# Latency reordering of the cross-attention pairs on TensorE, ScalarE and VectorE, with router work respread over the MoE chunks

A Trainium2 kernel in raw Bass, reviewed for correctness before it was run.

## The reference

~~~python
import numpy as np
import jax
import jax.numpy as jnp
def _softmax(x, axis=-1):
    return jax.nn.softmax(x, axis=axis)
def _gelu(x):
    return jax.nn.gelu(x, approximate=True)
def _silu(x):
    return jax.nn.silu(x)
def _sigmoid(x):
    return jax.nn.sigmoid(x)
def _layernorm(x, axis=-1, eps=1e-05):
    m = jnp.mean(x, axis=axis, keepdims=True)
    v = jnp.var(x, axis=axis, keepdims=True)
    return (x - m) / jnp.sqrt(v + eps)
def _scatter_add(tgt, idx, src, axis=0):
    return tgt.at[idx].add(src)
def _segment_sum(src, seg, n):
    return jax.ops.segment_sum(src, seg, n)
kernel_name = 'mk_flamingo_gated_d1_seqx_r8_0825c8'
def setup_inputs(seed: int=0):
    np.random.seed(seed)
    _w = jnp.asarray
    def _rec_inputs():
        import jax
        import jax.numpy as jnp
        _rk = jax.random.key(seed)
        x = -0.0003929 + 0.9999 * jax.random.normal(jax.random.fold_in(_rk, 1), (16, 64, 256), jnp.float32)
        _lenS = 64 - jax.random.randint(jax.random.fold_in(_rk, 7), (16,), 0, max(1, 64 // 4) + 1, jnp.int32)
        _lenS2 = 64 - jax.random.randint(jax.random.fold_in(_rk, 8), (16,), 0, max(1, 64 // 4) + 1, jnp.int32)
        _ctx_1024P = jax.random.normal(jax.random.fold_in(_rk, 11), (16, 16, 128), jnp.float32)
        _ctx_1024c = jax.random.dirichlet(jax.random.fold_in(_rk, 511), 0.3 * jnp.ones((16,), jnp.float32), (16, 64))
        _ctx_1024t = jnp.einsum('bsk,bkd->bsd', _ctx_1024c, _ctx_1024P)
        _ctx_1024t = _ctx_1024t * jax.lax.rsqrt(jnp.mean(jnp.square(_ctx_1024t)) + 1e-12) * 0.953939
        ctx_1024 = 0.000227908 + 0.99994 * (_ctx_1024t + 0.3 * jax.random.normal(jax.random.fold_in(_rk, 611), (16, 64, 128), jnp.float32))
        _g = jax.random.normal(jax.random.fold_in(_rk, 9001), (2, 1), jnp.float32)
        _g = jnp.sign(_g) * jnp.maximum(jnp.abs(_g), 1.0) + (_g == 0) * 1.0
        g_xattn = _g[0]
        g_ffn = _g[1]
        return (x, ctx_1024, g_xattn, g_ffn)
    x, ctx_1024, g_xattn, g_ffn = _rec_inputs()
    def _L0_xattn_setup():
        import jax, jax.numpy as jnp
        import numpy as np
        EPS = 1e-05
        def rmsnorm(x, g, eps=EPS):
            var = jnp.mean(jnp.square(x), axis=-1, keepdims=True)
            return x * jax.lax.rsqrt(var + eps) * g
        key = jax.random.key(seed)
        ks = jax.random.split(key, 8)
        B, Sq, Skv = (2, 512, 64)
        dim, cdim, H, D = (256, 128, 16, 128)
        inner = H * D
        s = lambda f: 1.0 / np.sqrt(f)
        return {'hidden_states': jax.random.normal(ks[0], (B, Sq, dim), jnp.float32), 'encoder_hidden_states': jax.random.normal(ks[1], (B, Skv, cdim), jnp.float32), 'Wq': jax.random.normal(ks[2], (dim, inner), jnp.float32) * s(dim), 'Wk': jax.random.normal(ks[3], (cdim, inner), jnp.float32) * s(cdim), 'Wv': jax.random.normal(ks[4], (cdim, inner), jnp.float32) * s(cdim), 'Wo': jax.random.normal(ks[5], (inner, dim), jnp.float32) * s(inner), 'gq': jnp.ones((D,), jnp.float32), 'gk': jnp.ones((D,), jnp.float32)}
    _L0_xattn_all = _L0_xattn_setup()
    _L0_xattn_in = {k: v for k, v in _L0_xattn_all.items() if k in ('Wq', 'Wk', 'Wv', 'Wo', 'gq', 'gk')}
    del _L0_xattn_all
    def _L0_ffn_setup():
        import jax, jax.numpy as jnp
        import numpy as np
        B, S, D = (2, 256, 256)
        H, HD = (16, 128)
        E, K, I = (16, 6, 176)
        SI = 352
        EPS = 1e-06
        def rmsnorm(x, w):
            v = jnp.mean(jnp.square(x), axis=-1, keepdims=True)
            return x * jax.lax.rsqrt(v + EPS) * w
        key = jax.random.key(seed)
        ks = jax.random.split(key, 14)
        s = 0.02
        return {'hidden_states': jax.random.normal(ks[0], (B, S, D), jnp.float32), 'ln1_w': jnp.ones((D,), jnp.float32), 'ln2_w': jnp.ones((D,), jnp.float32), 'wq': jax.random.normal(ks[1], (D, H * HD), jnp.float32) * s, 'wk': jax.random.normal(ks[2], (D, H * HD), jnp.float32) * s, 'wv': jax.random.normal(ks[3], (D, H * HD), jnp.float32) * s, 'wo': jax.random.normal(ks[4], (H * HD, D), jnp.float32) * s, 'gate_w': jax.random.normal(ks[5], (E, D), jnp.float32) * s, 'eg_w': jax.random.normal(ks[6], (E, I, D), jnp.float32) * s, 'eu_w': jax.random.normal(ks[7], (E, I, D), jnp.float32) * s, 'ed_w': jax.random.normal(ks[8], (E, D, I), jnp.float32) * s, 'sg_w': jax.random.normal(ks[9], (SI, D), jnp.float32) * s, 'su_w': jax.random.normal(ks[10], (SI, D), jnp.float32) * s, 'sd_w': jax.random.normal(ks[11], (D, SI), jnp.float32) * s}
    _L0_ffn_all = _L0_ffn_setup()
    _L0_ffn_in = {k: v for k, v in _L0_ffn_all.items() if k in ('ln1_w', 'ln2_w', 'wq', 'wk', 'wv', 'wo', 'gate_w', 'eg_w', 'eu_w', 'ed_w', 'sg_w', 'su_w', 'sd_w')}
    del _L0_ffn_all
    return {'x': x, 'ctx_1024': ctx_1024, 'g_xattn': g_xattn, 'g_ffn': g_ffn, 'L0_xattn_Wq': _L0_xattn_in['Wq'], 'L0_xattn_Wk': _L0_xattn_in['Wk'], 'L0_xattn_Wv': _L0_xattn_in['Wv'], 'L0_xattn_Wo': _L0_xattn_in['Wo'], 'L0_xattn_gq': _L0_xattn_in['gq'], 'L0_xattn_gk': _L0_xattn_in['gk'], 'L0_ffn_ln1_w': _L0_ffn_in['ln1_w'], 'L0_ffn_ln2_w': _L0_ffn_in['ln2_w'], 'L0_ffn_wq': _L0_ffn_in['wq'], 'L0_ffn_wk': _L0_ffn_in['wk'], 'L0_ffn_wv': _L0_ffn_in['wv'], 'L0_ffn_wo': _L0_ffn_in['wo'], 'L0_ffn_gate_w': _L0_ffn_in['gate_w'], 'L0_ffn_eg_w': _L0_ffn_in['eg_w'], 'L0_ffn_eu_w': _L0_ffn_in['eu_w'], 'L0_ffn_ed_w': _L0_ffn_in['ed_w'], 'L0_ffn_sg_w': _L0_ffn_in['sg_w'], 'L0_ffn_su_w': _L0_ffn_in['su_w'], 'L0_ffn_sd_w': _L0_ffn_in['sd_w']}
def reference(x, ctx_1024, g_xattn, g_ffn, L0_xattn_Wq, L0_xattn_Wk, L0_xattn_Wv, L0_xattn_Wo, L0_xattn_gq, L0_xattn_gk, L0_ffn_ln1_w, L0_ffn_ln2_w, L0_ffn_wq, L0_ffn_wk, L0_ffn_wv, L0_ffn_wo, L0_ffn_gate_w, L0_ffn_eg_w, L0_ffn_eu_w, L0_ffn_ed_w, L0_ffn_sg_w, L0_ffn_su_w, L0_ffn_sd_w):
    import jax
    import jax.numpy as jnp
    def _L0_xattn_ref(hidden_states, encoder_hidden_states, Wq, Wk, Wv, Wo, gq, gk):
        import jax, jax.numpy as jnp
        import numpy as np
        EPS = 1e-05
        def rmsnorm(x, g, eps=EPS):
            var = jnp.mean(jnp.square(x), axis=-1, keepdims=True)
            return x * jax.lax.rsqrt(var + eps) * g
        B, Sq, _ = hidden_states.shape
        Skv = encoder_hidden_states.shape[1]
        D = gq.shape[0]
        H = Wq.shape[1] // D
        scale = 1.0 / np.sqrt(D)
        q = (hidden_states @ Wq).reshape(B, Sq, H, D)
        k = (encoder_hidden_states @ Wk).reshape(B, Skv, H, D)
        v = (encoder_hidden_states @ Wv).reshape(B, Skv, H, D)
        q = rmsnorm(q, gq)
        k = rmsnorm(k, gk)
        scores = jnp.einsum('bqhd,bkhd->bhqk', q, k) * scale
        attn = jax.nn.softmax(scores, axis=-1)
        out = jnp.einsum('bhqk,bkhd->bqhd', attn, v)
        out = out.reshape(B, Sq, H * D)
        return out @ Wo
    def _L0_ffn_ref(hidden_states, ln1_w, ln2_w, wq, wk, wv, wo, gate_w, eg_w, eu_w, ed_w, sg_w, su_w, sd_w):
        import jax, jax.numpy as jnp
        import numpy as np
        B, S, D = (2, 256, 256)
        H, HD = (16, 128)
        E, K, I = (16, 6, 176)
        SI = 352
        EPS = 1e-06
        def rmsnorm(x, w):
            v = jnp.mean(jnp.square(x), axis=-1, keepdims=True)
            return x * jax.lax.rsqrt(v + EPS) * w
        b, s, d = hidden_states.shape
        x = hidden_states
        h = rmsnorm(x, ln1_w)
        q = (h @ wq).reshape(b, s, H, HD)
        k = (h @ wk).reshape(b, s, H, HD)
        v = (h @ wv).reshape(b, s, H, HD)
        scores = jnp.einsum('bqhd,bkhd->bhqk', q, k) / np.sqrt(HD).astype(np.float32)
        causal = jnp.tril(jnp.ones((s, s), bool))
        scores = jnp.where(causal, scores, jnp.float32(-1000000000.0))
        attn = jax.nn.softmax(scores, axis=-1)
        ao = jnp.einsum('bhqk,bkhd->bqhd', attn, v).reshape(b, s, H * HD) @ wo
        x = x + ao
        h = rmsnorm(x, ln2_w)
        t = h.reshape(-1, d)
        T = t.shape[0]
        logits = t @ gate_w.T
        probs = jax.nn.softmax(logits, axis=-1)
        topv, topi = jax.lax.top_k(probs, K)
        topv = topv / jnp.sum(topv, axis=-1, keepdims=True)
        cw = jnp.zeros((T, E), t.dtype).at[jnp.arange(T)[:, None], topi].add(topv)
        g = jnp.einsum('td,eid->eti', t, eg_w)
        u = jnp.einsum('td,eid->eti', t, eu_w)
        hh = jax.nn.silu(g) * u
        routed = jnp.einsum('eti,edi,te->td', hh, ed_w, cw)
        shared = jax.nn.silu(t @ sg_w.T) * (t @ su_w.T) @ sd_w.T
        out = x + (routed + shared).reshape(b, s, d)
        return out
    x = x + jnp.tanh(g_xattn[0]) * _L0_xattn_ref(_layernorm(x, axis=-1), ctx_1024, L0_xattn_Wq, L0_xattn_Wk, L0_xattn_Wv, L0_xattn_Wo, L0_xattn_gq, L0_xattn_gk)
    x = x + jnp.tanh(g_ffn[0]) * _L0_ffn_ref(_layernorm(x, axis=-1), L0_ffn_ln1_w, L0_ffn_ln2_w, L0_ffn_wq, L0_ffn_wk, L0_ffn_wv, L0_ffn_wo, L0_ffn_gate_w, L0_ffn_eg_w, L0_ffn_eu_w, L0_ffn_ed_w, L0_ffn_sg_w, L0_ffn_su_w, L0_ffn_sd_w)
    return x
_drawn_inputs = setup_inputs
def setup_inputs(seed=0):
    import zlib
    import numpy as np
    out = dict(_drawn_inputs(seed))
    spreads = {'L0_xattn_gq': (1.0, 0.2),
     'L0_xattn_gk': (1.0, 0.57),
     'L0_ffn_ln1_w': (1.0, 0.2),
     'L0_ffn_ln2_w': (1.0, 0.2)}
    factors = {}
    for name, (base, spread) in spreads.items():
        noise = np.random.default_rng([zlib.crc32(name.encode()), seed]).standard_normal(out[name].shape)
        drawn = base * np.exp(spread * noise) if base else spread * noise
        out[name] = jnp.asarray(drawn.astype(out[name].dtype))
    for name, factor in factors.items():
        out[name] = (out[name] * factor).astype(out[name].dtype)
    return out
~~~

## The kernel before

This version passed the check below.

Parts that the change does not touch are left out, as marked.

~~~python
from contextlib import ExitStack
import concourse.bass as bass
from concourse import mybir
F32 = mybir.dt.float32
F32R = mybir.dt.float32r
ALU = mybir.AluOpType
ACT = mybir.ActivationFunctionType
AX = mybir.AxisListType.X
P = 128
LN_EXP = "natural_log_exp_and_others"
SEQ = 64
HALVES = 2
class Counter:
    def __init__(self, sem):
        self.sem, self.n = sem, 0
    def mark(self, instruction):
        instruction.then_inc(self.sem, 1)
        self.n += 1
    def link(self, engine, instruction):
        self.mark(instruction)
        engine.wait_ge(self.sem, self.n)
class Unit:
# ... lines 23 to 54 left out
class Pair:
    def __init__(self, plan, kind, half, i):
# ... lines 57 to 62 left out
        self.needs_tokens, self.tokens_number = self.first, self.stage_number + 1
        self.deferred = kind == "a" and not (self.last and half == HALVES - 1)
        self.weighs_values = kind == "a" and half == 0
    def next(self):
        if not self.last:
            return Pair(self.plan, self.kind, self.half, self.i + 1)
        return self.plan.first_of(self.stage_number + 1)
    def prev(self):
        if not self.first:
            return Pair(self.plan, self.kind, self.half, self.i - 1)
        return self.plan.last_of(self.stage_number - 1) if self.stage_number else None
    def of(self, h):
        return 2 * (self.n - 1) + h + 1
class Plan:
    def __init__(self, stages, counts, straight, pieces):
        self.stages, self.counts, self.straight, self.pieces = stages, counts, straight, pieces
    def unit(self, stage_number, i):
        kind, half = self.stages[stage_number]
# ... lines 81 to 85 left out
    def piece(self, u, slot=0):
        if u.kind == "m" and not u.static:
            return None, None
        return self.pieces.get((u.kind, u.half, u.i, slot), (None, None))
    def run(self, engine, kind, half, body):
        if kind != "m":
            for i in range(self.counts[kind]):
                body(Pair(self, kind, half, i))
            return
        beside = [i for k, h, i, _ in self.pieces if (k, h) == (kind, half)]
        looped = (min(beside + [self.straight]) - 1) // 2
        body(Unit(self, kind, half, 0))
        with engine.Fori(0, looped) as j:
            body(Unit(self, kind, half, 1, j))
            body(Unit(self, kind, half, 2, j))
        for i in range(1 + 2 * looped, self.counts[kind]):
            body(Unit(self, kind, half, i))
def plan_of(heads, chunks, shared_chunks):
    pieces = {}
    pairs = heads // 2
    def beside_chunks(half, start, names, step):
        for n, name in enumerate(names.split()):
            pieces["m", half, start + n, 0] = (name, step)
    def beside_pairs(kind, half, step, **places):
        for name, (i, slot) in places.items():
            pieces[kind, half, i, slot] = (name, step)
    beside_pairs("a", 0, ("x", 1), stats=(pairs - 4, 0), norm=(pairs - 4, 1), turn=(pairs - 3, 0))
    for kind, half in (("a", 1), ("b", 0)):
        beside_pairs(kind, half, ("y", half != 1), stats=(2, 0), norm=(2, 1), sums=(3, 0), root=(3, 1), scale=(4, 0),
                     turn=(5, 0))
    beside_pairs("b", 1, ("t", 0), sums=(0, 1), root=(1, 0), scale=(1, 1), turn=(2, 0), logits=(3, 0), equals=(3, 1),
                 ties=(4, 0), better=(4, 1), ranks=(5, 0), best=(5, 1), weights=(6, 0), spread=(pairs - 1, 0))
    experts = "sums root scale turn logits equals ties better ranks best weights spread"
    beside_chunks(0, chunks - 14, experts, ("t", 1))
    beside_chunks(0, chunks - 2, "blend", ("t", 0))
    beside_chunks(1, chunks - shared_chunks - 1, "blend", ("t", 1))
    stages = [(kind, half) for kind in "abm" for half in range(HALVES)]
    return Plan(stages, {"a": pairs, "b": pairs, "m": chunks}, chunks - shared_chunks - 1, pieces)
def flamingo_layer(nc, x, ctx_t, ctx, head_a, head_b, pair_v, chunk_m, small, out, shared_units):
    TOK, D = x.shape
    H = head_a.shape[0]
    C = ctx_t.shape[0]
    CH = chunk_m.shape[0]
    E = 16
    SETUP = 8
    TOP = 6
    WARM_UP = 20
    SETTLE = 3
    HT = TOK // HALVES
    NT = HT // P
    KD = D // P
    SPB = P // SEQ
    NS = HT // SEQ
    SCALE = float(P) ** -0.5
    UNITS = 2 * P // E
    GROUPS = 2
    G = 2 * NT
    SHARED = -(-shared_units // P)
    assert C == P and D == 2 * P and HT == 512
    AQ, AK, AV, AO = 0, D, 0, C
    A1, A2 = D + P, C + D
    B1, B2 = 2 * D, D
    PAIR = 2 * P
    MG, MU = 0, D
    M1, M2 = 2 * D, D
    SM_GQ, SM_GK, SM_LN1, SM_LN2, SM_GX, SM_GF, SM_GATE = 0, 1, 2, 4, 6, 7, 8
    SM_ID = SM_GATE + KD * E
    SM_MASK = SM_ID + P
    SM_TIE = SM_MASK + SEQ
    SM_W = SM_TIE + E * E
    with ExitStack() as stack:
        def sb(name, shape, dt=F32):
            return stack.enter_context(nc.sbuf_tensor(name, shape, dt))
        def psum(name):
            return stack.enter_context(nc.psum_tensor(name, [P, 512], F32))
        def sem(name):
            return stack.enter_context(nc.semaphore(name))
# ... lines 163 to 216 left out
        rmax = sb("rmax", [P, 4, NT])
        pair1, pair2 = (a[:].rearrange("p h (a e f) -> p (h a) e f", e=E, f=E) for a in (sq_q, sq_k))
        cw = sb("cw", [P, NT, E, UNITS])
        acc = [psum("acc0"), psum("acc1")]
        bank_q, bank_k, bank_v = psum("bank_q"), psum("bank_k"), psum("bank_v")
        bank_s, bank_t, bank_p = psum("bank_s"), psum("bank_t"), psum("bank_p")
        ld_small, ld_ctx, ld_gates = sem("ld_small"), sem("ld_ctx"), sem("ld_gates")
        ld_ctxt = [sem(f"ld_ctxt{h}") for h in range(HALVES)]
# ... lines 225 to 235 left out
        A = stage_sems("a", "wq_hi wq_lo wk_hi wk_lo q_done k_done sq_q sq_k sq_k_hi sq_k_lo qt kt scores raw scaled max "
                       "sub exp sum inv norm t_done attn_t vo_done vo_hi vo_lo ssk_done ssq_done ln_q "
                       "ln_k r_k r_q pv_done pv_hi pv_lo wo_done")
        B = stage_sems("b", "wq_hi wq_lo wk_hi wk_lo wv_hi wv_lo wo_hi wo_lo q_done k_done v_done qt kt vs scores scaled "
                       "max sub exp sum inv norm t_done attn_t_lo attn_t pv_done pv_hi pv_lo wo_done")
        M = stage_sems("m", "wg_hi wg_lo wu_hi wu_lo wd_hi wd_lo g_done u_done silu weighted hh hh_hi hh_lo down")
# ... lines 242 to 255 left out
        down_part = sem("down_part")
        out_ready = sem("out_ready")
        def groups(ap):
            return ap.rearrange("p (g k) -> p g k", k=SEQ)
        def sequence_at(u, t, s):
            if u.kind == "a":
                return t * SPB + s
            return t // 2 * 4 + s * 2 + t % 2
        def by_tile(ap):
            return ap.rearrange("p (h n q) -> p h n q", h=2, q=SEQ)
        def by_row(ap, row):
            return ap.rearrange("p h (b r n) -> p h b r n", r=SPB, n=P)[:, :, :, row, :]
        stages = {"a": A, "b": B, "m": M}
        plan = plan_of(H, CH, SHARED)
        STAGES = plan.stages
        PREP = {(step, half): n for n, (step, half) in enumerate((s_, h_) for s_ in "xyt" for h_ in range(HALVES))}
        piece_at, run_units = plan.piece, plan.run
        def turn_banks(u):
            return (bank_t, bank_p) if u.kind == "a" else (bank_p, bank_s if u.kind == "b" else bank_t)
        def query_bank(u, h):
            return bank_v if u.kind == "a" and h else bank_q
        def value_bank(h):
            return (bank_p, bank_t)[h]
        def gate_bank(u):
            return (bank_q, bank_v)[u.parity]
        def up_bank(u):
            return (bank_k, bank_s)[u.parity]
        x_v = x.rearrange("(h t p) d -> h p t d", h=HALVES, p=P)
        out_v = out.rearrange("(h t p) d -> h p t d", h=HALVES, p=P)
        block = stack.enter_context(nc.Block())
        @block.sync
        def _(sp):
            def load_a1(u, h):
                sp.dma_start(raw_a1[h][:], head_a[2 * u.i + h, :, 0:A1]).then_inc(ld_a1[h], 16)
            def load_a2(u, h):
                sp.dma_start(raw_a2[h][:], head_a[2 * u.i + h, :, A1:A1 + A2]).then_inc(ld_a2[h], 16)
            def load_b1(u, h):
# ... lines 293 to 306 left out
            PAIRS = H // 2
# ... lines 308 to 310 left out
            for h in range(2):
                load_a1(a0, h)
                if not h:
                    sp.dma_start(sm[:], small).then_inc(ld_small, 16)
                    sp.dma_start(ctxt[:, 0:HT], ctx_t[:, 0:HT]).then_inc(ld_ctxt[0], 16)
# ... lines 316 to 376 left out
        def _(pe):
            def project(bank, w_hi, w_lo, m_hi, m_lo, chunks=KD):
                n = 0
                for k in range(chunks):
# ... lines 381 to 436 left out
            def project_queries(u, h):
# ... lines 438 to 442 left out
                pe.wait_ge(stage["wq_lo"], u.of(h))
                project(query_bank(u, h), wq_hi[h], wq_lo[h], tokens_hi(u), tokens_lo(u)).then_inc(stage["q_done"], 1)
            def project_keys(u, h):
                stage = stages[u.kind]
# ... lines 447 to 479 left out
            def norm_q(u):
                pe.wait_ge(A["sq_q"], u.of(1))
                pe.wait_ge(A["qt"], u.of(0))
                for h in range(2):
# ... lines 484 to 496 left out
            def scores(u):
# ... lines 498 to 508 left out
                last.then_inc(stage["scores"], 1)
            def turn_attn(u):
                stage = stages[u.kind]
                pe.wait_ge(stage["norm"], u.n)
# ... lines 513 to 535 left out
            def turn_tokens(step, banks):
                pe.wait_ge(tok_ready, PREP[step] + 1)
                for k, bank in enumerate(banks):
                    for t in range(NT):
                        last = nc.tensor.transpose(bank[:, t * P:(t + 1) * P], hn[:, t, k * P:(k + 1) * P], ident)
                    last.then_inc(pe_tr, 1)
            def prepare(u):
                piece, step = piece_at(u)
                if piece in ("turn", "logits", "spread") and u.kind == "b":
                    pe.wait_ge(B["scaled"], u.n)
                if piece == "turn":
                    turn_tokens(step, turn_banks(u))
                    return [(xt_lo_ready, KD * PREP[step] + k + 1) for k in range(KD)]
                if piece == "logits":
                    pe.wait_ge(xt_ready, step[1] + 1)
                    pe.wait_ge(xt_lo_ready, KD * (PREP[step] + 1))
# ... lines 552 to 557 left out
                    return [(xt_lo_ready, KD * (PREP[step] + 1)), (logits_sub, step[1] + 1)]
                if piece == "spread":
                    pe.wait_ge(cw_ready, step[1] + 1)
                    for g, bank in enumerate(turn_banks(u)):
                        experts = slice(g * E // GROUPS, (g + 1) * E // GROUPS)
                        for t in range(NT):
                            last = nc.tensor.transpose(bank[:, t * P:(t + 1) * P],
                                                       cw[:, t, experts, :].rearrange("p e n -> p (e n)"), ident)
                    last.then_inc(pe_cw, 1)
                    return [(unit_w_ready, step[1] + 1)]
                return []
            def release(held):
                for semaphore, value in held:
                    pe.wait_ge(semaphore, value)
            def cross_pair(u):
# ... lines 573 to 578 left out
                if nxt.kind == "a":
                    if prev and prev.weighs_values:
                        pe.wait_ge(A["vo_lo"], prev.n)
                    project_keys(nxt, 0)
                pe.wait_ge(A["ln_q"], u.n)
                project_queries(nxt, 0)
                project_keys(nxt, int(nxt.kind == "a"))
                if prev:
                    output(prev, 0)
                held = prepare(u)
                if nxt.kind == "a":
                    project_queries(nxt, 1)
                if prev:
                    output(prev, 1)
                if nxt.kind == "a":
                    if u.weighs_values:
                        value_out(u)
                    release(held[:1])
                    turn_attn(u)
                    release(held[1:])
                    if not prev:
                        pe.wait_ge(A["ln_k"], u.n)
                    norm_k(nxt)
                else:
                    project_queries(nxt, 1)
                    turn_attn(u)
                    project_values(nxt, False)
                    context_values(u)
                    project_keys(nxt, 1)
                    project_values(nxt, True)
            def self_pair(u):
                prev, nxt = u.prev(), u.next()
                scores(u)
                for h in range(2):
                    output(prev, h)
                held = prepare(u)
                if nxt.kind == "b":
                    project_queries(nxt, 0)
                    project_keys(nxt, 0)
                else:
                    project_gate(nxt)
                turn_attn(u)
                if nxt.kind == "b":
                    project_queries(nxt, 1)
                    project_values(nxt, False)
                else:
                    project_up(nxt)
                release(held[:1])
                for h in range(2):
                    head_values(u, h)
                if nxt.kind == "b":
                    project_keys(nxt, 1)
                    project_values(nxt, True)
                release(held[1:])
            def chunk(u):
                prev, nxt = u.prev(), u.next()
# ... lines 635 to 639 left out
                if nxt:
                    project_up(nxt)
                prepare(u)
                output_chunk(u)
            pe.wait_ge(setup_pool, SETUP)
            for _ in range(WARM_UP):
                nc.tensor.matmul(bank_s[:], zeros[:, 0:P], zeros[:], start=True, stop=True)
            pe.wait_ge(ld_small, 16)
            start = plan.first_of(0)
            turn_tokens(("x", 0), (bank_p, bank_t))
            project_keys(start, 0)
            for _ in range(SETTLE):
                nc.tensor.matmul(bank_s[:], zeros[:, 0:P], zeros[:], start=True, stop=True)
            project_keys(start, 1)
            for h in range(2):
# ... lines 655 to 660 left out
        def _(act_e):
            def rough_root(step):
                act_e.wait_ge(var_ready, PREP[step] + 1)
                act.link(act_e, nc.scalar.activation(st[:, 1, :], st[:, 0, :], ACT.Ln))
                nc.scalar.activation(st[:, 1, :], st[:, 1, :], ACT.Exp, scale=-0.5).then_inc(rough, 1)
            def mean_squares(source):
                for t in range(NT):
                    act.link(act_e, nc.scalar.activation(junk[:], source[:, t, :], ACT.Square, scale=float(D) ** -0.5,
                                                         accum_out=ms[:, t:t + 1]))
            def root_of_squares():
                act.link(act_e, nc.scalar.activation(st[:, 1, :], ms[:], ACT.Ln, bias=eps6[:, 0:1]))
                nc.scalar.activation(st[:, 1, :], st[:, 1, :], ACT.Exp, scale=-0.5).then_inc(rough, 1)
            def take_tokens(step, banks):
                kind, half = step
# ... lines 675 to 686 left out
                if kind == "t":
                    last.then_inc(xt_ready, 1)
            def prepare(u, slot=0):
                piece, step = piece_at(u, slot)
                if piece == "norm":
# ... lines 692 to 707 left out
                if piece == "spread":
# ... lines 709 to 711 left out
                    last.then_inc(unit_w_ready, 1)
            def square_q(u, h):
                act_e.wait_ge(A["q_done"], u.of(h))
                nc.scalar.activation(sq_q[:, h], query_bank(u, h)[:], ACT.Square, scale=SCALE).then_inc(A["sq_q"], 1)
            def take_k(u, h):
                stage = stages[u.kind]
                act_e.wait_ge(stage["k_done"], u.of(h))
                nc.scalar.activation(kt[:, h], bank_k[:], ACT.Copy).then_inc(stage["kt"], 1)
            def square_k(u, h, target, signal):
                act_e.wait_ge(A["kt"], u.of(h))
                nc.scalar.activation(target[:, h], kt[:, h], ACT.Square, scale=SCALE).then_inc(signal, 1)
            def take_v(u, second_tiles):
                act_e.wait_ge(B["v_done"], 2 * u.n - (not second_tiles))
                if u.n > 1:
                    act_e.wait_ge(B["pv_done"], u.of(1) - 2)
# ... lines 727 to 729 left out
            def log_q(u):
                act_e.wait_ge(A["ssq_done"], u.n)
                nc.scalar.activation(ln_q[:], bank_q[:, 0:G], ACT.Ln, bias=eps5[:, 0:1]).then_inc(A["ln_q"], 1)
            def log_k(u):
                act_e.wait_ge(A["ssk_done"], u.n)
                nc.scalar.activation(ln_k[:], groups(bank_p[:]), ACT.Ln, bias=eps5[:, 0:1]).then_inc(A["ln_k"], 1)
            def root_q(u):
                act_e.wait_ge(A["ln_q"], u.n)
                nc.scalar.activation(r_q[:], ln_q[:], ACT.Exp, scale=-0.5).then_inc(A["r_q"], 1)
            def root_k(u):
                act_e.wait_ge(A["ln_k"], u.n)
                nc.scalar.activation(r_k[:], ln_k[:], ACT.Exp, scale=-0.5).then_inc(A["r_k"], 1)
            def exponentials(u):
                stage = stages[u.kind]
                act_e.wait_ge(stage["sub"], u.n)
                nc.scalar.activation(ex[:], sc_sub[:], ACT.Exp).then_inc(stage["exp"], 1)
            def take_rows(u):
                act_e.wait_ge(A["t_done"], u.n)
                nc.scalar.activation(rows_t[:].rearrange("p n h q -> p h n q"), by_tile(bank_t[:]), ACT.Copy)\
                    .then_inc(A["attn_t"], 1)
            def take_turned(u):
                act_e.wait_ge(B["t_done"], u.n)
                for r, signal in ((0, B["attn_t_lo"]), (1, B["attn_t"])):
                    rows = slice(r * SEQ, (r + 1) * SEQ)
                    nc.scalar.activation(attn_t[rows, :, r, :], groups(bank_t[rows, :]), ACT.Copy).then_inc(signal, 1)
            def take_context_values(u):
                act_e.wait_ge(A["pv_done"], u.n)
# ... lines 757 to 766 left out
            def gate(u):
                act_e.wait_ge(M["g_done"], u.done())
                if not u.very_first:
                    act_e.wait_ge(M["weighted"], u.done(1))
                nc.scalar.activation(gs, gate_bank(u)[:], ACT.Silu).then_inc(M["silu"], 1)
            def split_hidden(u):
                if u.in_first_pair:
                    act_e.wait_ge(B["wo_done"], plan.last_of(u.stage_number - 1).of(u.i))
                else:
                    act_e.wait_ge(M["down"], u.done(2))
                for part, number in u.parts(HT):
                    act_e.wait_ge(M["hh"], number)
                    nc.scalar.activation(pv_hi[:, u.parity, part], hh[:, part], ACT.Copy).then_inc(M["hh_hi"], 1)
            def cross_pair(u):
                prev, nxt = u.prev(), u.next()
                root_k(u)
                log_q(u)
                root_q(u)
                if prev:
                    take_context_values(prev)
                take_k(nxt, 0)
                if nxt.kind == "a":
                    square_k(nxt, 0, sq_k, A["sq_k"])
                    square_k(nxt, 0, sq_k_hi, A["sq_k_hi"])
                    take_k(nxt, 1)
                exponentials(u)
                prepare(u)
                if nxt.kind == "a":
                    square_q(nxt, 0)
                    square_k(nxt, 1, sq_k, A["sq_k"])
                    square_k(nxt, 1, sq_k_hi, A["sq_k_hi"])
                    square_q(nxt, 1)
                    if u.weighs_values:
                        take_value_out(u)
                    if u.very_first:
                        split_context(1)
                    prepare(u, 1)
                take_rows(u)
                if nxt.kind == "a":
                    log_k(nxt)
                else:
                    take_v(nxt, False)
                    take_context_values(u)
                    take_k(nxt, 1)
            def self_pair(u):
                nxt = u.next()
                after = nxt.next()
                take_v(u, True)
                exponentials(u)
                prepare(u)
                if nxt.kind == "b":
                    take_k(nxt, 0)
                    if after.kind == "m":
                        split_up(after, nxt.of(0))
                take_turned(u)
                if nxt.kind == "m":
                    gate(nxt)
                prepare(u, 1)
                for h in range(2):
                    take_head_values(u, h)
# ... lines 827 to 836 left out
                act_e.wait_ge(ld_m2[u.parity], u.loads())
                nc.scalar.activation(wo_hi[u.parity][:], raw_m2[u.parity][:], ACT.Copy).then_inc(M["wd_hi"], 1)
            def split_up(u, used):
                act_e.wait_ge(B["k_done"] if u.in_first_pair else M["u_done"], used)
                act_e.wait_ge(ld_m1[u.parity], u.loads())
                nc.scalar.activation(wk_hi[u.parity][:], raw_m1[u.parity][:, MU:MU + D], ACT.Copy).then_inc(M["wu_hi"], 1)
            def chunk(u):
                nxt = u.next()
                after = nxt.next() if nxt else None
                if nxt:
                    gate(nxt)
                if u.very_first:
                    split_hidden(u)
                    split_down(u)
                if nxt:
                    split_down(nxt)
                if after:
                    split_up(after, u.done())
                if nxt:
                    split_hidden(nxt)
                prepare(u)
            def split_context(half):
                act_e.wait_ge(ld_ctxt[half], 16)
                toks = slice(half * HT, (half + 1) * HT)
                nc.scalar.activation(ctxt_hi[:, toks], ctxt[:, toks], ACT.Copy).then_inc(ctxt_hi_ready, 1)
            for t in range(1, NT, 2):
                act_e.dma_start(xs[:, 0, t], x_v[0, :, t]).then_inc(ld_x[0][t], 16)
            act_e.wait_ge(ld_gates, 16)
            nc.scalar.activation(tg[:], gates[:], ACT.Tanh).then_inc(setup_act, 1)
            act_e.preload_act_table_set(LN_EXP)
            act_e.wait_ge(setup_pool, SETUP)
            rough_root(("x", 0))
            split_context(0)
            act_e.wait_ge(setup_dve, 1)
            start = plan.first_of(0)
            take_tokens(("x", 0), (bank_p, bank_t))
            for h in range(2):
                take_k(start, h)
                square_k(start, h, sq_k, A["sq_k"])
                square_k(start, h, sq_k_hi, A["sq_k_hi"])
            for h in range(2):
                square_q(start, h)
            log_k(start)
            bodies = {"a": cross_pair, "b": self_pair, "m": chunk}
            for kind, half in STAGES:
# ... lines 882 to 885 left out
        def _(v):
# ... lines 887 to 900 left out
            others = rt[:, 2].unsqueeze(2).to_broadcast([P, NT, E, E])
            def prepare_piece(piece, step, u=None):
                if not piece:
                    return
                kind, half = step
# ... lines 906 to 944 left out
                if piece == "logits":
                    v.wait_ge(pe_gate, half + 1)
                    logits = turn_banks(u)[1][:, 0:NT * E].rearrange("p (t e) -> p t e", e=E)
                    link(nc.vector.tensor_reduce(rmax[:, 0, :], logits, AX, ALU.max))
                    nc.vector.tensor_tensor(rt[:, 0], logits, per_expert(rmax[:, 0, :]), ALU.subtract).then_inc(logits_sub, 1)
                if piece == "equals":
                    v.wait_ge(logits_exp, half + 1)
# ... lines 952 to 955 left out
                if piece == "ties":
                    tie = sm[:, SM_TIE:SM_TIE + E * E].rearrange("p (e f) -> p e f", f=E).unsqueeze(1)
                    link(nc.vector.tensor_tensor(pair1, pair1, tie.to_broadcast([P, NT, E, E]), ALU.mult))
                if piece == "better":
                    link(nc.vector.tensor_tensor(pair2, others, mine, ALU.is_gt))
                if piece == "ranks":
                    link(nc.vector.tensor_tensor(pair1, pair1, pair2, ALU.add))
                if piece == "best":
                    link(nc.vector.tensor_reduce(rt[:, 3], pair1, AX, ALU.add))
                    link(nc.vector.tensor_scalar(rt[:, 4], rt[:, 3], float(TOP), None, ALU.is_lt))
                    link(nc.vector.tensor_tensor(rt[:, 5], rt[:, 4], rt[:, 2], ALU.mult))
                if piece == "weights":
                    link(nc.vector.tensor_reduce(rmax[:, 3, :], rt[:, 5], AX, ALU.add))
                    link(nc.vector.reciprocal(rmax[:, 1, :], rmax[:, 3, :]))
# ... lines 970 to 983 left out
            def scale_scores(u):
                stage = stages[u.kind]
                found = groups(bank_s[:])
                if u.kind == "a":
                    v.wait_ge(A["r_k"], u.n)
# ... lines 989 to 998 left out
                v.wait_ge(stage["scaled"], u.n)
                nc.vector.tensor_reduce(sc_max[:], sc[:], AX, ALU.max).then_inc(stage["max"], 1)
            def subtract_max(u):
                stage = stages[u.kind]
                v.wait_ge(stage["max"], u.n)
                nc.vector.tensor_tensor(sc_sub[:], sc[:], sc_max[:].unsqueeze(2).to_broadcast([P, G, SEQ]),
                                        ALU.subtract).then_inc(stage["sub"], 1)
            def normalise(u):
                stage = stages[u.kind]
                v.wait_ge(stage["exp"], u.n)
                nc.vector.tensor_reduce(ex_sum[:], ex[:], AX, ALU.add).then_inc(stage["sum"], 1)
                v.wait_ge(stage["sum"], u.n)
                nc.vector.reciprocal(ex_inv[:], ex_sum[:]).then_inc(stage["inv"], 1)
                v.wait_ge(stage["inv"], u.n)
                nc.vector.tensor_tensor(attn[:], ex[:], ex_inv[:].unsqueeze(2).to_broadcast([P, G, SEQ]), ALU.mult)\
                    .then_inc(stage["norm"], 1)
            def take_q(u, h):
                if u.kind == "a":
                    v.wait_ge(A["sq_q"], u.of(h))
                    nc.vector.tensor_tensor(qt[:, h], query_bank(u, h)[:], gqk[:].to_broadcast([P, HT]), ALU.mult)\
                        .then_inc(A["qt"], 1)
                else:
                    v.wait_ge(B["q_done"], u.of(h))
                    nc.vector.tensor_copy(qt[:, h], query_bank(u, h)[:]).then_inc(B["qt"], 1)
            def split_queries(u, h, user):
                if user:
                    v.wait_ge(stages[user.kind]["q_done"], user.of(h))
                if u.kind == "a":
                    v.wait_ge(ld_a1[h], 16 * u.n)
                    nc.vector.tensor_copy(wq_hi[h][:], raw_a1[h][:, AQ:AQ + D]).then_inc(A["wq_hi"], 1)
                elif u.kind == "b":
                    v.wait_ge(ld_b1[h], 16 * u.n)
                    nc.vector.tensor_copy(wq_hi[h][:], raw_b1[h][:, 0:D]).then_inc(B["wq_hi"], 1)
                else:
                    v.wait_ge(ld_m1[h], 16)
                    nc.vector.tensor_copy(wq_hi[h][:], raw_m1[h][:, MG:MG + D]).then_inc(M["wg_hi"], 1)
            def split_keys(u, h, user):
# ... lines 1036 to 1060 left out
            def weigh_gate(u):
                if u.needs_tokens:
                    v.wait_ge(unit_w_ready, u.half + 1)
                if u.static and u.i >= CH - SHARED:
                    weights = ones[:].to_broadcast([P, HT])
                else:
                    weights = unit_w[u.half][:, u.offset % GROUPS, :]
                v.wait_ge(M["silu"], u.done())
                nc.vector.tensor_tensor(gu, gs, weights, ALU.mult).then_inc(M["weighted"], 1)
            def multiply_up(u):
                v.wait_ge(M["weighted"], u.done())
                v.wait_ge(M["u_done"], u.done())
                if not u.very_first:
                    v.wait_ge(M["hh_hi"], u.done(1))
                for part, _ in u.parts(HT):
# ... lines 1076 to 1089 left out
                        v.wait_ge(down_part, half + 1)
                    if kind == "m" and b == 1:
                        v.wait_ge(M["down"], last.done())
                    if kind == "b":
                        nc.vector.tensor_tensor(ys[:, half, two], part, ys[:, half, two], ALU.add).then_inc(acc_free, 1)
                        continue
                    gate = tg[:, 0:1] if kind == "a" else tg[:, 1:2]
                    singly = kind == "m" and half == HALVES - 1 and b == 1
                    for own in ((slice(0, 1), slice(1, 2)) if singly else (slice(0, 2),)):
                        into = xs[:, half, two][:, own]
                        nc.vector.scalar_tensor_tensor(into, part[:, own], gate, into, ALU.mult, ALU.add)\
                            .then_inc(out_ready if kind == "m" else acc_free, 1)
                if kind != "m":
                    v.wait_ge(acc_free, STAGES.index((kind, half)) * 2 + 2)
            def cross_pair(u):
                prev, nxt = u.prev(), u.next()
                after = nxt.next()
                scale_scores(u)
                if prev:
                    split_context_values(prev)
                subtract_max(u)
                if nxt.kind == "b":
                    split_values(nxt)
                take_q(nxt, 0)
                split_queries(after, 0, nxt)
                split_keys(after, 0, nxt)
                normalise(u)
                prepare_piece(*piece_at(u), u)
                take_q(nxt, 1)
                split_queries(after, 1, nxt)
                if u.first and prev:
                    read_acc(prev)
                if not u.deferred:
                    split_context_values(u)
                split_keys(after, 1, nxt)
                prepare_piece(*piece_at(u, 1), u)
                if u.weighs_values:
                    split_value_out(u)
            def self_pair(u):
                prev, nxt = u.prev(), u.next()
                after = nxt.next()
                scale_scores(u)
                subtract_max(u)
                if nxt.kind == "b":
                    split_values(nxt)
                normalise(u)
                if nxt.kind == "b":
                    take_q(nxt, 0)
                if u.first:
                    read_acc(prev)
                if nxt.kind == "b":
                    split_queries(after, 0, nxt)
                    split_keys(after, 0, nxt)
                for h in range(2):
                    split_out(u, h)
                prepare_piece(*piece_at(u), u)
                if nxt.kind == "b":
                    take_q(nxt, 1)
# ... lines 1148 to 1152 left out
                if nxt.kind == "b":
                    split_queries(after, 1, nxt)
                prepare_piece(*piece_at(u, 1), u)
                if nxt.kind == "b":
                    split_keys(after, 1, nxt)
            def chunk(u):
# ... lines 1159 to 1162 left out
                if u.very_first:
                    split_hidden(u)
                    read_acc(u.prev())
                with_scalar = piece_at(u)[0] in ("turn", "logits", "spread")
                if not with_scalar:
                    prepare_piece(*piece_at(u), u)
                if nxt:
                    weigh_gate(nxt)
# ... lines 1171 to 1173 left out
                if with_scalar:
                    prepare_piece(*piece_at(u), u)
                if u.last:
                    read_acc(u)
            prepare_piece("stats", ("x", 0))
            start = plan.first_of(0)
            split_queries(start, 0, None)
            split_keys(start, 0, None)
            prepare_piece("norm", ("x", 0))
            split_queries(start, 1, None)
            split_keys(start, 1, None)
# ... lines 1185 to 1201 left out
        def _(pool):
# ... lines 1203 to 1238 left out
            def split_squares(u, h):
                pool.wait_ge(A["sq_k"], u.of(h))
                pool.wait_ge(A["sq_k_hi"], u.of(h))
                rest(sq_k_lo[:, h], sq_k[:, h], sq_k_hi[:, h], A["sq_k_lo"])
            def cross_pair(u):
# ... lines 1244 to 1293 left out
_INS = ["x", "ctx_t", "ctx", "head_a", "head_b", "pair_v", "chunk_m", "small"]
def lay_out(i, np):
# ... lines 1296 to 1298 left out
    D = x.shape[1]
    ctx = a["ctx_1024"].reshape(x.shape[0], -1)
    C = ctx.shape[1]
    K = D // P
    def in_heads(w, chunks):
        h = w.shape[1] // P
        return w.reshape(chunks, P, h, P).transpose(2, 1, 0, 3).reshape(h, P, chunks * P)
# ... lines 1306 to 1314 left out
    E, I, _ = a["L0_ffn_eg_w"].shape
    units = 2 * P // E
    def in_chunks(experts, shared):
        e = experts.reshape(2, E // 2, I // units, units, D).transpose(2, 0, 1, 3, 4).reshape(E * I, D)
        pad = np.zeros((-shared.shape[0] % P, D), f)
# ... lines 1320 to 1335 left out
def kernel(**inputs):
# ... lines 1337 to 1341 left out
    aps = [nc.dram_tensor(f"in_{n}", laid[n].shape, mybir.dt.from_np(laid[n].dtype), kind="ExternalInput").ap() for n in _INS]
    out = nc.dram_tensor("out", laid["x"].shape, F32, kind="ExternalOutput").ap()
# ... lines 1344 to 1347 left out
~~~

## The change

The change shortens the critical path of each cross-attention pair. Softmax (`exponentials`, `normalise`) runs earlier, key norms (`norm_k`, `log_k`) go ahead of the attention transpose, and the query copy starts as soon as its projection is done. The two token-transpose banks are swapped so that the bank `norm_k` needs is released first. In the expert chunks the routing pieces start one chunk sooner, with a gap before `weights`, and ScalarE takes the `root` piece ahead of the hidden split.

~~~diff
--- before.py
+++ after.py
@@ -104,9 +104,10 @@
     pieces = {}
     pairs = heads // 2
     def beside_chunks(half, start, names, step):
         for n, name in enumerate(names.split()):
-            pieces["m", half, start + n, 0] = (name, step)
+            if name != "-":
+                pieces["m", half, start + n, 0] = (name, step)
     def beside_pairs(kind, half, step, **places):
         for name, (i, slot) in places.items():
             pieces[kind, half, i, slot] = (name, step)
     beside_pairs("a", 0, ("x", 1), stats=(pairs - 4, 0), norm=(pairs - 4, 1), turn=(pairs - 3, 0))
@@ -114,10 +115,10 @@
         beside_pairs(kind, half, ("y", half != 1), stats=(2, 0), norm=(2, 1), sums=(3, 0), root=(3, 1), scale=(4, 0),
                      turn=(5, 0))
     beside_pairs("b", 1, ("t", 0), sums=(0, 1), root=(1, 0), scale=(1, 1), turn=(2, 0), logits=(3, 0), equals=(3, 1),
                  ties=(4, 0), better=(4, 1), ranks=(5, 0), best=(5, 1), weights=(6, 0), spread=(pairs - 1, 0))
-    experts = "sums root scale turn logits equals ties better ranks best weights spread"
-    beside_chunks(0, chunks - 14, experts, ("t", 1))
+    experts = "sums root scale turn logits equals ties better ranks best - weights spread"
+    beside_chunks(0, chunks - 15, experts, ("t", 1))
     beside_chunks(0, chunks - 2, "blend", ("t", 0))
     beside_chunks(1, chunks - shared_chunks - 1, "blend", ("t", 1))
     stages = [(kind, half) for kind in "abm" for half in range(HALVES)]
     return Plan(stages, {"a": pairs, "b": pairs, "m": chunks}, chunks - shared_chunks - 1, pieces)
@@ -270,9 +271,9 @@
         STAGES = plan.stages
         PREP = {(step, half): n for n, (step, half) in enumerate((s_, h_) for s_ in "xyt" for h_ in range(HALVES))}
         piece_at, run_units = plan.piece, plan.run
         def turn_banks(u):
-            return (bank_t, bank_p) if u.kind == "a" else (bank_p, bank_s if u.kind == "b" else bank_t)
+            return (bank_p, bank_s if u.kind == "b" else bank_t)
         def query_bank(u, h):
             return bank_v if u.kind == "a" and h else bank_q
         def value_bank(h):
             return (bank_p, bank_t)[h]
@@ -593,13 +594,13 @@
                 if nxt.kind == "a":
                     if u.weighs_values:
                         value_out(u)
                     release(held[:1])
-                    turn_attn(u)
-                    release(held[1:])
                     if not prev:
                         pe.wait_ge(A["ln_k"], u.n)
                     norm_k(nxt)
+                    release(held[1:])
+                    turn_attn(u)
                 else:
                     project_queries(nxt, 1)
                     turn_attn(u)
                     project_values(nxt, False)
@@ -784,28 +785,27 @@
                 root_q(u)
                 if prev:
                     take_context_values(prev)
                 take_k(nxt, 0)
+                exponentials(u)
                 if nxt.kind == "a":
                     square_k(nxt, 0, sq_k, A["sq_k"])
                     square_k(nxt, 0, sq_k_hi, A["sq_k_hi"])
                     take_k(nxt, 1)
-                exponentials(u)
+                    square_k(nxt, 1, sq_k, A["sq_k"])
+                    square_k(nxt, 1, sq_k_hi, A["sq_k_hi"])
+                    square_q(nxt, 0)
                 prepare(u)
                 if nxt.kind == "a":
-                    square_q(nxt, 0)
-                    square_k(nxt, 1, sq_k, A["sq_k"])
-                    square_k(nxt, 1, sq_k_hi, A["sq_k_hi"])
                     square_q(nxt, 1)
                     if u.weighs_values:
                         take_value_out(u)
                     if u.very_first:
                         split_context(1)
                     prepare(u, 1)
+                    log_k(nxt)
                 take_rows(u)
-                if nxt.kind == "a":
-                    log_k(nxt)
-                else:
+                if nxt.kind != "a":
                     take_v(nxt, False)
                     take_context_values(u)
                     take_k(nxt, 1)
             def self_pair(u):
@@ -851,11 +851,15 @@
                 if nxt:
                     split_down(nxt)
                 if after:
                     split_up(after, u.done())
+                early = piece_at(u)[0] == "root"
+                if early:
+                    prepare(u)
                 if nxt:
                     split_hidden(nxt)
-                prepare(u)
+                if not early:
+                    prepare(u)
             def split_context(half):
                 act_e.wait_ge(ld_ctxt[half], 16)
                 toks = slice(half * HT, (half + 1) * HT)
                 nc.scalar.activation(ctxt_hi[:, toks], ctxt[:, toks], ACT.Copy).then_inc(ctxt_hi_ready, 1)
@@ -1013,9 +1017,9 @@
                 nc.vector.tensor_tensor(attn[:], ex[:], ex_inv[:].unsqueeze(2).to_broadcast([P, G, SEQ]), ALU.mult)\
                     .then_inc(stage["norm"], 1)
             def take_q(u, h):
                 if u.kind == "a":
-                    v.wait_ge(A["sq_q"], u.of(h))
+                    v.wait_ge(A["q_done"], u.of(h))
                     nc.vector.tensor_tensor(qt[:, h], query_bank(u, h)[:], gqk[:].to_broadcast([P, HT]), ALU.mult)\
                         .then_inc(A["qt"], 1)
                 else:
                     v.wait_ge(B["q_done"], u.of(h))
@@ -1104,28 +1108,28 @@
             def cross_pair(u):
                 prev, nxt = u.prev(), u.next()
                 after = nxt.next()
                 scale_scores(u)
+                subtract_max(u)
                 if prev:
                     split_context_values(prev)
-                subtract_max(u)
                 if nxt.kind == "b":
                     split_values(nxt)
+                normalise(u)
                 take_q(nxt, 0)
                 split_queries(after, 0, nxt)
                 split_keys(after, 0, nxt)
-                normalise(u)
                 prepare_piece(*piece_at(u), u)
                 take_q(nxt, 1)
                 split_queries(after, 1, nxt)
                 if u.first and prev:
                     read_acc(prev)
                 if not u.deferred:
                     split_context_values(u)
                 split_keys(after, 1, nxt)
-                prepare_piece(*piece_at(u, 1), u)
                 if u.weighs_values:
                     split_value_out(u)
+                prepare_piece(*piece_at(u, 1), u)
             def self_pair(u):
                 prev, nxt = u.prev(), u.next()
                 after = nxt.next()
                 scale_scores(u)
~~~

## The check

The check is the build for the chip, then a run in the instruction-level simulator with its race detector on. The run must end, and the outputs must be finite and agree with the reference within bounds. The ways it can end:

A. it passes
B. a data race: two accesses to the same memory (SBUF, PSUM or DRAM) that nothing orders, a PSUM bank conflict among them
C. a semaphore race: a wait that different increments can meet, or an increment or clear that is not ordered with a wait and can change what the wait sees
D. deadlock or hang: instructions wait on each other for ever, whether the build finds the cycle, the simulator stops, or the run times out
E. NaN or inf turns up in an output or on the way
F. wrong values: finite, but they differ from the reference by more than the check allows
G. a read of memory that was never written or still holds another tile's data, or an access out of bounds
H. the build refuses the kernel: no space, an operand or instruction that the hardware rules do not allow, or a check of the builder such as low-precision accumulation
I. the chip stops the program with an error

## The review, before the run

**Least trusted: `take_q` for kind "a".** The wait changes from `A["sq_q"]` to `A["q_done"]`. Two engines read the same PSUM bank for each query head:
- ScalarE: `square_q` runs `activation(sq_q[:, h], query_bank(u, h)[:], ACT.Square)` after `act_e.wait_ge(A["q_done"], u.of(h))`.
- VectorE: `take_q` runs `tensor_tensor(qt[:, h], query_bank(u, h)[:], ...)`, now after that same `q_done` value.

Both read all 512 columns and 128 partitions of `bank_q` (h=0) or `bank_v` (h=1).

The old wait carried no data of `sq_q`, since `take_q` never reads `sq_q`. It also put VectorE's read after ScalarE's. The other shared bank reads visible here look like hi/lo splits, where the second reader needs the first reader's output.

Another path could still order the two reads. VectorE reaches `take_q(nxt, 0)` after `normalise(u)`, which waits on `exp(u)`. ScalarE issues `exponentials(u)`, then two `square_k`, `take_k`, two more `square_k`, then `square_q(nxt, 0)`. `exp` precedes both reads and orders neither against the other. For h=1, `take_q(nxt, 1)` and `square_q(nxt, 1)` share only `q_done` as well. The opening pair has the same exposure.

The Trainium skill's PSUM page says two engines on one bank and quadrant at once collide, ScalarE reads against VectorE reads included, with wrong data. If the detector counts only pairs with a write, this passes; that is the main doubt.

**Later writers of those banks.** `norm_q` still waits `A["sq_q"]` at `u.of(1)` and `A["qt"]` at `u.of(0)`. TensorE therefore does not overwrite `bank_q` early. `bank_v` is rewritten only after that `sq_q` wait. Safe on the ScalarE side.

**Bank swap.** `turn_banks` gives (bank_p, bank_t) for "a". `held[0]` covers bank_p and is released before `norm_k`, whose output `log_k` reads from bank_p. `held[1]` covers bank_t and is released before `turn_attn`. The two-entry `held` list matches KD = 2. Without `prev`, the `ln_k` wait still precedes `norm_k`. With `prev`, `ln_q(u)` implies `ln_k(u)` because `root_k` waits for it first. Both `output(prev, h)` calls also precede `norm_k`.

**Deadlock.** TensorE runs `norm_k(nxt)` then `turn_attn(u)`, and ScalarE runs `log_k(nxt)` then `take_rows(u)`; the orders agree. `exponentials(u)` needs `sub(u)`, and VectorE now issues that before `split_context_values(prev)`. `take_context_values(prev)` precedes `exponentials` on ScalarE, so there is no cycle. `split_value_out` before slot 1 matches ScalarE's `take_value_out` before `prepare(u, 1)`. GpSimd's body is hidden, but its `split_squares` waits only on ScalarE squares, of which head 1's now come ahead of `prepare(u)` and head 0's behind `exponentials(u)`.

**Single buffers.** `attn` is rewritten after `exp(u)`, which depends on `scores(u)`, issued after `turn_attn(prev)`. `ex` and `sc_sub` stay chained through `sub` and `exp`. `sq_k` is rewritten after `log_k` of the previous pair, hence after `norm_k` and after GpSimd's `split_squares` read `sq_k` for it. `rows_t` is rewritten after `t_done(u)`, past `context_values(prev)`. Safe.

**Chunks.** There are 2816/128 = 22 routed and 3 shared chunks, so CH = 25. `sums` moves from 11 to 10 and `best` from 20 to 19; 20 is empty; `weights` 21, `spread` 22 and `blend` 23 stay. `looped` becomes (10−1)//2 = 4, covering 1 to 8, with 9 to 24 static. No unit is lost, and "-" creates no piece. The early `root` uses `ms` from the preceding chunk on the same engine, with an unchanged count of `rough`.

**Numerics and layout.** No formula, shape or dtype changes. No new unwritten read appears.

Chances: A 0.33, B 0.55, C 0.02, D 0.05, E 0.01, F 0.02, G 0.01, H 0.01, I 0.00.
Forecast: B

## The result

The version failed with a data race.

~~~text
PsumBankConflict: PSUM bank conflict (core 0): Activation READ(bank_q) and the earlier DVE READ(bank_q) both use PSUM bank 2, partitions 0-31, and nothing orders them: the earlier instruction is DVE instruction #26 and engine Activation is only synchronized with DVE instructions through #25. Two engines may not access one 2048-byte PSUM bank within the same 32-partition quadrant at the same time, reads included and whether or not their bytes overlap (here partitions 0-127 on DVE and 0-127 on Activation): the bank is one single-ported RAM per partition and the hardware does not arbitrate. On trn2 the NEFF runs to completion and NRT reports TRAINIUM_NC_ERROR_TYPE_PSUM_COLLISION (NRT_EXEC_COMPLETED_WITH_ERR, code 1004), a colliding read can return corrupted data and a colliding Activation or DVE write is mostly dropped; measured for every pairing of a PE write, an Activation read or write and a DVE read or write in one block, clean across quadrants and across banks. Order the two with a semaphore wait, or put them on different banks. (neuron-cc's scheduler fences such pairs, in a pass concourse does not run; Tile serializes the accesses to each PSUM bank.)
Prior Instruction I-6496 : DVE TensorTensor wait:S[a_q_done]>=1 out=[dt.float32@qt_set:[[1024, 128], [1, 512]]] in=[dt.float32@bank_q_set:[[512, 128], [1, 512]], dt.float32@gqk_set:[[1, 128], [0, 512]]] op=AluOpType.mult  update:S[a_qt]++1
Current Instruction I-5176 : ACT Activation wait:S[a_q_done]>=1 out=[dt.float32@sq_q_set:[[1024, 128], [1, 512]]] in=[dt.float32@bank_q_set:[[512, 128], [1, 512]], 0, 0.08838834764831845, 0] func=ActivationFunctionType.Square  update:S[a_sq_q]++1
~~~

## The repair

A later version passed the same check. Against the failing version:

~~~diff
--- before.py
+++ after.py
@@ -1012,19 +1012,19 @@
                 v.wait_ge(stage["exp"], u.n)
                 nc.vector.tensor_reduce(ex_sum[:], ex[:], AX, ALU.add).then_inc(stage["sum"], 1)
                 v.wait_ge(stage["sum"], u.n)
                 nc.vector.reciprocal(ex_inv[:], ex_sum[:]).then_inc(stage["inv"], 1)
                 v.wait_ge(stage["inv"], u.n)
                 nc.vector.tensor_tensor(attn[:], ex[:], ex_inv[:].unsqueeze(2).to_broadcast([P, G, SEQ]), ALU.mult)\
                     .then_inc(stage["norm"], 1)
             def take_q(u, h):
                 if u.kind == "a":
-                    v.wait_ge(A["q_done"], u.of(h))
+                    v.wait_ge(A["sq_q"], u.of(h))
                     nc.vector.tensor_tensor(qt[:, h], query_bank(u, h)[:], gqk[:].to_broadcast([P, HT]), ALU.mult)\
                         .then_inc(A["qt"], 1)
                 else:
                     v.wait_ge(B["q_done"], u.of(h))
                     nc.vector.tensor_copy(qt[:, h], query_bank(u, h)[:]).then_inc(B["qt"], 1)
             def split_queries(u, h, user):
                 if user:
                     v.wait_ge(stages[user.kind]["q_done"], user.of(h))
                 if u.kind == "a":
~~~

## Why

**Fault.** In `take_q` the change replaced `v.wait_ge(A["sq_q"], u.of(h))` with `v.wait_ge(A["q_done"], u.of(h))`. ScalarE's `square_q` waits for the same value, `act_e.wait_ge(A["q_done"], u.of(h))`. Both instructions then read all of `query_bank(u, h)[:]`, which is 128 partitions by 512 fp32 columns, one whole PSUM bank.

`A["q_done"]` is incremented by TensorE after the query projection. It orders the projection before each reader, but it says nothing about one reader relative to the other.

**How the message comes about.** `of(h)` is `2 * (self.n - 1) + h + 1`. A wait of 1 means n = 1 and h = 0, so this is the first head of the opening pair. In the tool's record both the DVE TensorTensor (`bank_q` times `gqk`, into `qt`) and the ACT Square (`bank_q` into `sq_q`) carry `wait:S[a_q_done]>=1`.

The opening ScalarE code issues `take_k` and `square_k` for both heads and then `square_q(start, h)`. None of these waits for `A["qt"]`, the semaphore that `take_q` increments. The tool puts ScalarE's knowledge of VectorE at instruction #25, while the bank read is #26.

The reverse order was missing too, because VectorE no longer waited for `A["sq_q"]`. Two engines were therefore free to read bank 2 in the same quadrants at once, and the check counts reads against reads.

Before the change, `square_q` incremented `A["sq_q"]` on completion and VectorE waited for it. `take_q` uses no byte of `sq_q`, so the wait looks removable as a data dependency. In the printed code its work was to serialise the two readers of the bank.

**Later pairs and head 1.** From the printed code the same hole is open there. In a later pair VectorE reaches `take_q(nxt, 0)` after `normalise(u)`, which waits for `exp`. The `exp` increment hangs on an instruction that ScalarE issues before `square_q(nxt, 0)`, so `exp` orders neither read against the other. Head 1 uses `bank_v` with the same two waits. The report names one conflict, in the opening pair; the others were not run on their own.

**Repair.** The single changed line puts back `v.wait_ge(A["sq_q"], u.of(h))`. The chain is then projection, `q_done`, ScalarE square, `sq_q`, VectorE multiply. It holds for every pair and both heads, because `square_q` increments once per head and `of(h)` counts two per pair. This is a real ordering, so it cures the conflict and does not merely hide it from the check.

**What has nothing to do with it.** The repair keeps everything else: the swapped `turn_banks`, `norm_k` ahead of `turn_attn`, the earlier `exponentials` and `normalise`, the moved `log_k`, the respread router pieces and the early `root`. That version passed, so none of these faults the check.

The restored wait also fits the new order. On ScalarE `square_q(nxt, 0)` comes after `exponentials(u)` and before `prepare(u)`, so VectorE's `take_q(nxt, 0)`, issued after `normalise(u)`, has its increment coming.

**Not settled.** The evidence does not show how much time the shorter wait would have saved. Putting the two reads on different banks, which the tool text also offers, was not run.

## On a chip

Yes, if the two reads overlap in time: the Trainium skill's PSUM page reports that a ScalarE read against a VectorE read on one bank and quadrant raised the collision error in every measured execute, and that colliding reads mostly return wrong data. Here that could corrupt `qt` or `sq_q`. No chip run of this kernel is shown, so whether they overlap there is not known.

## The review in hindsight

The review named the cause and chose the right letter. The deciding step was to ask what the old wait protected: "The old wait carried no data, since `take_q` never reads `sq_q`. Its one effect was to put VectorE's read after ScalarE's." It then looked for another path, found that `exp` orders neither read against the other, and noted that "The opening pair has the same exposure", which is where the tool stopped.

One real weakness is the 0.33 left on A, for the case that the detector counts only pairs with a write. The check's list already names a PSUM bank conflict among its races, and the review itself cited the measured read-against-read rule, so that doubt deserved less.

Its clearances of the bank swap, the TensorE and ScalarE reordering and the chunk plan are borne out by the repair, which keeps all of them.

## What to carry to other kernels

When a wait is moved to an earlier semaphore, ask what the old wait ordered besides data. Two engines that only read one PSUM bank in the same quadrants still need an order between them, and a shared producer semaphore does not give it. For each PSUM bank, list every ScalarE and VectorE reader as well as the writers, and find the wait that puts each pair in sequence, in the opening code as well as in the steady loop.
